# A change to a kernel

A Trainium2 kernel in raw Bass. Each change is traced through the code before it is run; then its result is given, and at the end why.

## The inputs

The reference program's inputs, by name, type and shape:

~~~text
x: float32 [8, 100, 256]
ctx_1024: float32 [8, 361, 256]
mask_Bx1x1xS2_bf1: bool [8, 1, 1, 361]
g_xattn: float32 [2]
g_ffn: float32 [2]
L0_xattn_Wq: float32 [256, 1024]
L0_xattn_Wkv: float32 [256, 2048]
L0_xattn_Wout: float32 [1024, 256]
L0_xattn_bout: float32 [256]
L0_ffn_w_ln1: float32 [256]
L0_ffn_Wq: float32 [256, 1024]
L0_ffn_Wkva: float32 [256, 64]
L0_ffn_Wkvb: float32 [32, 512]
L0_ffn_Wo: float32 [1024, 256]
L0_ffn_w_ln2: float32 [256]
L0_ffn_Wgate: float32 [256, 8]
L0_ffn_expert_bias: float32 [8]
L0_ffn_Wg: float32 [8, 256, 128]
L0_ffn_Wu: float32 [8, 256, 128]
L0_ffn_Wd: float32 [8, 128, 256]
L0_ffn_sWg: float32 [1, 256, 128]
L0_ffn_sWu: float32 [1, 256, 128]
L0_ffn_sWd: float32 [1, 128, 256]
L1_xattn_w_q: float32 [256, 256]
L1_xattn_b_q: float32 [256]
L1_xattn_w_k: float32 [256, 256]
L1_xattn_b_k: float32 [256]
L1_xattn_w_v: float32 [256, 256]
L1_xattn_b_v: float32 [256]
L1_xattn_w_o: float32 [256, 256]
L1_xattn_b_o: float32 [256]
L1_ffn_centroid: float32 [8, 256]
L1_ffn_Wg: float32 [8, 256, 684]
L1_ffn_bg: float32 [8, 684]
L1_ffn_W1: float32 [8, 256, 684]
L1_ffn_b1: float32 [8, 684]
L1_ffn_W2: float32 [8, 684, 256]
L1_ffn_b2: float32 [8, 256]
~~~

## The kernel

This version passes the check below. Parts that the changes do not touch are left out, as marked.

~~~python
from contextlib import ExitStack
import numpy as np
# ... lines 3 to 8 stand in the diff
ACT = mybir.ActivationFunctionType
AX_X = mybir.AxisListType.X
B, S, D = 8, 100, 256
KV = 361
KVE = KV + KV % 2
T = B * S
P = 128
KD = D // P
HALF = T // 2
HB = HALF // S
H0, DH0 = 16, 64
TI0 = H0 * DH0 // P
NC = -(-KV // S)
# ... lines 22 to 27 left out
CH = 121
CHS = [CH, CH, KV - 2 * CH]
NEG = -1.0e30
EPS = 1e-5
THETA = 100000.0
def program(nc, t):
    with ExitStack() as ctx:
        base = {}
        def sb(name, shape, dt=F32):
            base[name] = -(-nc.sbuf_base // 32) * 32
# ... lines 38 to 44 stand in the diff
        XC = sb("XC", [P, KD, T])
        SQ = sb("SQ", [P, KD, T])
        STD = sb("STD", [P, 2, HALF])
        CTX = sb("CTX", [P, 3, KD, KVE])
        RQ = sb("RQ", [P, 6400])
        RO = sb("RO", [P, 6400])
        RW = sb("RW", [P, 12640])
        RB = sb("RB", [P, 11400])
        WK = sb("WK", [P, 6, 400])
        IDN = sb("IDN", [P, P])
        AVG = sb("AVG", [P, P])
        HS = sb("HS", [P, TI0 * H0])
        CS = sb("CS", [P, 2, S])
        CM = sb("CM", [S, S])
# ... lines 59 to 66 left out
        RT = sb("RT", [S, 14, B * 8])
        RTC = sb("RTC", [S, 8, B])
# ... lines 69 to 73 left out
        PS = ctx.enter_context(nc.psum_tensor("PS", [P, 8, 512], F32))
        def cut(region, at, n, parts=P):
            return region[0:parts, at:at + n]
        WQ0 = cut(RW, 0, 2048).rearrange("p (k c) -> p k c", k=KD)
        WKV0 = cut(RW, 2048, 4096).rearrange("p (k c) -> p k c", k=KD)
        WOUT0 = cut(RW, 6144, 2048).rearrange("p (t c) -> p t c", t=TI0)
        PROD = cut(RW, 8192, 1200).rearrange("p (s c) -> p s c", s=3)
        VSB = cut(RW, 9392, 1200).rearrange("p (s c) -> p s c", s=3)
        PV = cut(RW, 10592, 800).rearrange("p (s c) -> p s c", s=2)
        SE = cut(RW, 11392, 1200, H0).rearrange("p (s c) -> p s c", s=3)
        SPREAD = part("SPREAD", [H0, TI0, P], "SQ", 0)
        WKV0H = part("WKV0H", [P, KD, 2 * TI0 * P], "RB", 6912)
        WKV0L = part("WKV0L", [P, KD, 2 * TI0 * P], "RW", 2048)
        CTXH = part("CTXH", [P, 3, KD, KVE], "WK", 0)
        CTXL = part("CTXL", [P, 3, KD, KVE], "CTX", 0)
        PRODH = part("PRODH", [P, 4, HALF], "XC", 0)
        PRODL = part("PRODL", [P, 4, HALF], "Y", 0)
        HSR = part("HSR", [P, TI0 * H0], "RB", 3328 + 4 * HALF)
        SEH = part("SEH", [H0, 2, HALF], "RB", 3328)
        SEL = part("SEL", [H0, 2, HALF], "RB", 3328 + 2 * HALF)
        QT0 = cut(RQ, 0, TI0 * T).rearrange("p (t c) -> p t c", t=TI0)
        OT0 = cut(RO, 0, TI0 * T).rearrange("p (t c) -> p t c", t=TI0)
        WQT = cut(RB, 0, 2048).rearrange("p (t c) -> p t c", t=8)
        GKV = cut(RB, 2048, 1024).rearrange("p (t c) -> p t c", t=8)
        WKVA = cut(RB, 3072, 256).rearrange("p (k c) -> p k c", k=KD)
        WQA = cut(RB, 3328, 2048).rearrange("p (k c) -> p k c", k=KD)
        BDV = cut(RB, 5376, 512).rearrange("p (t c) -> p t c", t=4)
        WO0 = cut(RB, 5888, 1024).rearrange("p (t c) -> p t c", t=4)
# ... lines 102 to 107 stand in the diff
        UT = cut(RO, 0, 3200).rearrange("p (t c) -> p t c", t=4)
        SMB = cut(RO, 3200, 1600, S).rearrange("p (s c) -> p s c", s=2)
        PB = cut(RO, 4800, 1600, S).rearrange("p (s c) -> p s c", s=2)
        WGU0 = cut(RW, 0, 4608).rearrange("p (w c) -> p w c", w=2 * KD)
        WD0 = cut(RW, 4608, 2304).rearrange("p (t c) -> p t c", t=E0 + 1)
        WGU0L = part("WGU0L", [P, 2 * KD, (E0 + 1) * I0], "RW", 0)
        WD0L = part("WD0L", [P, E0 + 1, D], "RW", 4608)
        WGU0H = part("WGU0H", [P, 2 * KD, (E0 + 1) * I0], "RB", 4480)
        WD0H = part("WD0H", [P, E0 + 1, D], "RB", 9088)
# ... lines 117 to 122 left out
        WGT0 = cut(RW, 6912, 16).rearrange("p (k c) -> p k c", k=KD)
        W1A = cut(RW, 6928, 2048).rearrange("p (w k c) -> p w k c", w=4, k=KD)
        MK8 = cut(RW, 8976, 722, S)
        MKB = cut(RW, 9698, 2888, S).rearrange("p (b c) -> p b c", b=B)
        QCH = part("QCH", [P, KD, T], "RQ", 0)
        QCL = part("QCL", [P, KD, T], "RQ", KD * T)
        VP = cut(RQ, 3200, 3072, CH).rearrange("p (s a c d) -> p s a c d", s=2, a=2, c=3)
        KTH = part("KTH", [P, 2, KD, KVE], "XC", 0)
        KTL = part("KTL", [P, 2, KD, KVE], "RW", 4480)
        QXH = part("QXH", [P, 2, KD, 8, S], "RO", 0)
        QXL = part("QXL", [P, 2, KD, 8, S], "RO", 3200)
# ... lines 134 to 140 stand in the diff
        CENT = cut(RW, 96, 16).rearrange("p (k c) -> p k c", k=KD)
        CENT2 = cut(RW, 112, 16).rearrange("p (k c) -> p k c", k=KD)
        CSQ = cut(RW, 144, 8, S)
        CENTSQ = cut(RW, 128, 16).rearrange("p (k c) -> p k c", k=KD)
        EXPERT = 4 * HID1 + HT1 * D
        RINGH = part("RINGH", [P, 2, EXPERT], "RW", 192)
        RINGL = part("RINGL", [P, 2, EXPERT], "RB", 0)
        SIL = WK[:, 0:3, :]
        HT = WK[:, 3:6, :]
        QS = WK[:, 0:3, :]
        SH = WK[:, 3:6, :]
        names = """ld_x ld_const ld_cols ld_wq0 ld_wkv0 ld_wout0 ld_g ld_ctx0 ld_ctx1 ld_ctx2 ld_b ld_b2
            ld_moe0 ld_c ld_mask ld_d ld_ring0 ld_ring1 st_out
# ... lines 154 to 160 stand in the diff
            c_q c_qv c_qx c_kp c_k c_ksb c_kl c_ql c_v c_vsb c_s c_max c_exp c_rec c_p c_t c_tsb c_o c_osb c_out c_outsb c_x c_mask""".split()
        sem = {n: ctx.enter_context(nc.semaphore(n)) for n in names}
        def wait(eng, name, n):
            if n > 0:
                eng.wait_ge(sem[name], n)
        def sig(ins, name, n=1):
            ins.then_inc(sem[name], n)
        def half(n):
            return slice(n * HALF, (n + 1) * HALF)
        def tok(b):
            return slice(b * S, (b + 1) * S)
        NORM = [(X, XC, "layer"), (X, Y, "layer"), (Y, XC, 0), (Y, XC, 2), (X, XC, "layer"), (X, XC, "layer")]
# ... lines 173 to 197 left out
        HEADS1 = [(ti, par, j) for ti in range(KD) for par in range(2) for j in range(4)]
# ... lines 199 to 202 left out
        def _(sp):
            def load(dst, src, name):
                sig(sp.dma_start(dst, src), name, 16)
            load(X[:, :, :], t["xT"], "ld_x")
            for dst, name in ((IDN, "ident"), (AVG, "avg"), (HS, "headsum"), (CS, "rope"), (CM, "causal"),
                              (PAR, "parity"), (RANK, "rank"), (ONES, "ones")):
                load(dst[:, :] if len(dst.shape) == 2 else dst[:, :, :], t[name], "ld_const")
# ... lines 210 to 248 left out
            wait(sp, "b_usb", 2 * B)
# ... lines 250 to 263 left out
        def _(pe):
            def mm(out, lhsT, rhs, start, stop):
                return pe.matmul(out, lhsT, rhs, start=start, stop=stop)
# ... lines 267 to 306 left out
            def keys(b):
# ... lines 308 to 310 left out
                for ti in range(TI0):
                    i = TI0 * b + ti
                    wait(pe, "a_prod", i - 1)
                    sig(project_a(PS[:, i % 2, 0:KVE], b, ti), "a_k")
                    if ti >= LAG0:
                        sim(b, ti - LAG0)
            def values(b):
                wait(pe, "spread", 1)
                wait(pe, "a_wl", 4)
                for ti in range(TI0):
                    i = TI0 * b + ti
                    wait(pe, "a_vsb", i - 1)
                    sig(project_a(PS[:, 4 + i % 2, 0:KVE], b, TI0 + ti), "a_v")
# ... lines 324 to 327 left out
                    mm(PS[:, 6 + i % 2, 0:KVE], SPREAD[:, ti, :], SEH[:, b % 2, 0:KVE], True, False)
                    sig(mm(PS[:, 6 + i % 2, 0:KVE], SPREAD[:, ti, :], SEL[:, b % 2, 0:KVE], False, True), "a_pb")
# ... lines 330 to 339 left out
            for n in range(2):
                for mo in range(KD):
                    for ti in range(TI0):
                        m = mm(PS[:, 2 * n + mo, 0:HALF], WOUT0[:, ti, mo * P:(mo + 1) * P], OT0[:, ti, half(n)],
# ... lines 344 to 346 left out
            for i in range(4):
                wait(pe, "b_wasb", i - 1)
                for ti in range(4):
                    c = i // 2
                    tq = 4 * (i % 2) + ti
                    m = mm(PS[:, 6 + i % 2, ti * P:(ti + 1) * P], WQT[:, tq, c * P:(c + 1) * P], GKV[:, tq, :], True, True)
                sig(m, "b_wa")
            for i in range(2):
                wait(pe, "b_wasb", i + 3)
                for j in range(2):
                    m = mm(PS[:, 6 + i, j * D:(j + 1) * D], BDV[:, 2 * i + j, :], WO0[:, 2 * i + j, :], True, True)
                sig(m, "b_wa")
            norm(1)
            norm(2)
            for n in range(2):
                wait(pe, "n_out", 4 + n + 1)
                wait(pe, "a_osb", 4)
                for k in range(KD):
                    m = mm(PS[:, n, 0:HALF], WKVA[:, k, :], XC[:, k, half(n)], k == 0, k == 1)
                sig(m, "b_ck")
            for b in range(B):
                for k in range(KD):
                    m = mm(PS[0:S, 2, b * LAT:(b + 1) * LAT], XC[:, k, tok(b)], WKVA[:, k, 0:LAT], k == 0, k == 1)
# ... lines 370 to 376 stand in the diff
                sig(m, "b_q")
            def qk(i):
# ... lines 379 to 392 stand in the diff
                for q in range(2):
                    wait(pe, "b_tsb", 2 * i + q - 1)
                    for x in range(4):
                        m = pe.transpose(PS[0:S, 4 + q, x * S:(x + 1) * S], PB[:, i % 2, (4 * q + x) * S:(4 * q + x + 1) * S],
                                         IDN[0:S, 0:S])
                    sig(m, "b_t")
            def mix(i):
                b, g = divmod(i, 2)
                wait(pe, "b_tsb", 2 * i + 2)
                wait(pe, "b_usb", i - 1)
                for j in range(4):
                    at = (4 * (j % 2) + j // 2) * S
# ... lines 405 to 417 stand in the diff
                    for ti in range(4):
                        m = mm(PS[:, 2 * n + mo, 0:HALF], WOA[:, ti, mo * P:(mo + 1) * P], UT[:, ti, half(n)],
                               ti == 0, ti == 3)
                    sig(m, "b_o")
            norm(3)
            def mixture(which, tiles):
                first = (0, N0)[which]
                before = (0, 2 * len(TILES0))[which]
# ... lines 426 to 430 left out
                for b in range(B):
                    out = PS[0:S, 0, b * 8:(b + 1) * 8]
                    if which == 0:
                        wait(pe, "ld_moe0", 48)
                        pairs = [(XC[:, k, tok(b)], WGT0[:, k, :]) for k in range(KD)]
                    else:
                        pairs = [(XC[:, k, tok(b)], CENT2[:, k, :]) for k in range(KD)]
                        pairs += [(SQ[:, k, tok(b)], ONES[:, 0:8]) for k in range(KD)]
                    for c, (lhsT, rhs) in enumerate(pairs):
                        m = mm(out, lhsT, rhs, c == 0, c == len(pairs) - 1)
# ... lines 441 to 450 left out
                def up(i):
                    n = i % 2
                    hi, lo = parts(i)[0]
# ... lines 454 to 456 left out
                    for c, name in enumerate(("m_g", "m_u")):
                        out = PS[0:w, 4 + c + 2 * (i % 2), 0:HALF]
                        for k in range(KD):
                            mm(out, hi[:, KD * c + k, :], XH[:, k, half(n)], k == 0, False)
                            mm(out, hi[:, KD * c + k, :], XL[:, k, half(n)], False, False)
                            m = mm(out, lo[:, KD * c + k, :], XH[:, k, half(n)], False, k == 1)
                        sig(m, name)
                def down(i):
                    n = i % 2
                    hi, lo = parts(i)[1]
                    wait(pe, "w_lo", before + 2 * (i // 2) + 2)
                    wait(pe, "m_lo", first + i + 1)
                    for mo in range(KD):
                        out, cols = PS[:, 2 * n + mo, 0:HALF], slice(mo * P, (mo + 1) * P)
                        mm(out, hi[:, cols], HTH[0:w, i % 3, :], which == 0 and i < 2, False)
                        mm(out, hi[:, cols], HTL[0:w, i % 3, :], False, False)
                        m = mm(out, lo[:, cols], HTH[0:w, i % 3, :], False, i >= count - 2)
# ... lines 474 to 483 left out
                for i in range(16):
                    e, n = divmod(i, 2)
# ... lines 486 to 488 left out
                    lhsT = ONE8[:, e:e + 1].to_broadcast([8, P])
                    mm(PS[:, i % 4, 0:HALF], lhsT, WT8H[:, half(n)], True, False)
                    sig(mm(PS[:, i % 4, 0:HALF], lhsT, WT8L[:, half(n)], False, True), "r_wb")
                for i in range(2, count + 2):
                    if i < count:
                        up(i)
                    if i == 2:
                        wait(pe, "r_wbsb", 8 * which + 8)
                        wait(pe, "r_wbdv", 8 * which + 8)
                        if which:
                            for n in range(2):
                                for mo in range(KD):
                                    mm(PS[:, 2 * n + mo, 0:HALF], B2E[:, mo * P:(mo + 1) * P], WT8[:, half(n)],
# ... lines 502 to 507 left out
            for i in range(4):
                n, mo = divmod(i, 2)
                wait(pe, "n_out", 8 + n + 1)
                wait(pe, "m_x", 4)
                for k in range(KD):
                    m = mm(PS[:, i, 0:HALF], W1A[:, 0, k, mo * P:(mo + 1) * P], XC[:, k, half(n)], k == 0, k == 1)
                sig(m, "c_q")
            def project(b, part_):
# ... lines 516 to 519 left out
                if part_ < 4:
                    m_, k = divmod(part_, KD)
                    wait(pe, "c_kl", 2 * b + m_)
                    m = mm(PS[:, 7, 0:KV], W1A[:, 1, k, m_ * P:(m_ + 1) * P], CTX[:, ci % 3, k, 0:KV], k == 0, k == 1)
# ... lines 524 to 531 left out
                for k in range(KD):
                    m = mm(PS[0:CHS[c], 7, at:at + D], CTX[:, ci % 3, k, c * CH:c * CH + CHS[c]], W1A[:, 2, k, :],
                           k == 0, k == 1)
                if c:
                    sig(m, "c_v")
            def scores(i):
                b, h = i // 16, i % 16
                if h == 0:
# ... lines 540 to 547 stand in the diff
                mm(out, q[0], k[1], False, False)
# ... lines 549 to 557 stand in the diff
                wait(pe, "c_tsb", i + 1)
                if i % 16 == 0:
                    wait(pe, "c_vsb", 4 * b + 4)
                    wait(pe, "c_osb", b)
# ... lines 562 to 568 stand in the diff
            for i in range(16 * B + MIX):
                if i < 16 * B:
                    scores(i)
                if 0 <= i - TURN < 16 * B:
                    turn_p(i - TURN)
                if i >= MIX:
                    mix_v(i - MIX)
                if i % 16 in PARTS and i // 16 + 1 < B:
# ... lines 577 to 579 left out
            for k in range(KD):
                m = mm(PS[0:S, 7, 0:8], ONES[:, 0:S], CENTSQ[:, k, :], k == 0, k == KD - 1)
            sig(m, "r_c")
            for n in range(2):
                for mo in range(KD):
                    for ti in range(KD):
                        m = mm(PS[:, 2 * n + mo, 0:HALF], W1A[:, 3, ti, mo * P:(mo + 1) * P], OT1[:, ti, half(n)],
# ... lines 587 to 591 left out
        def _(act):
# ... lines 593 to 609 left out
            def add_bias(name, first, col, gate, done, slots):
                for i in range(4):
                    n, mo = divmod(i, 2)
# ... lines 613 to 621 left out
            for i in range(2 * TI0):
                ti, n = divmod(i, 2)
                wait(act, "a_q", i + 1)
                sig(act.activation(QT0[:, ti, half(n)], PS[:, 4 + i % 2, 0:HALF], ACT.Copy, scale=DH0 ** -0.5), "a_qsb")
                if i in W_PIECES:
                    wait(act, "ld_wkv0", 16)
                    sig(act.copy(w_piece(WKV0H, W_PIECES.index(i)), w_piece(WKV0, W_PIECES.index(i))), "a_wh")
            def context_hi(b):
                wait(act, f"ld_ctx{b % 3}", 16 * (b // 3 + 1))
                wait(act, "a_v", TI0 * (b - 2))
                sig(act.copy(CTXH[:, b % 3, :, 0:KV], CTX[:, b % 3, :, 0:KV]), "a_ch")
# ... lines 633 to 636 left out
            def vcopy(b):
                wait(act, "init", 1)
                for ti in range(TI0):
# ... lines 640 to 642 left out
                    sig(act.copy(VSB[:, i % 3, 0:KV], PS[:, 4 + i % 2, 0:KV]), "a_vsb")
            def products_hi(b, tis):
                for ti in tis:
# ... lines 646 to 648 left out
                    sig(act.copy(PRODH[:, i % 4, 0:KV], PROD[:, i % 3, 0:KV]), "a_rh")
# ... lines 650 to 661 left out
            add_bias("a_out", 0, 0, 0, "a_osb", [WK[:, i, :] for i in range(4)])
            for i in range(6):
                wait(act, "b_wa", i + 1)
                if i < 4:
                    dst = WQA[:, i // 2, 512 * (i % 2):512 * (i % 2) + 512]
                    src = PS[:, 6 + i % 2, :]
                else:
                    dst = WOA[:, 2 * (i - 4):2 * (i - 4) + 2, :]
                    src = PS[:, 6 + i % 2, :].rearrange("p (t c) -> p t c", t=2)
                sig(act.copy(dst, src), "b_wasb")
            norm(1)
            norm(2)
            for n in range(2):
                wait(act, "b_ck", n + 1)
                sig(act.copy(CK[:, half(n)], PS[:, n, 0:HALF]), "b_cks")
            wait(act, "b_lt", 1)
            sig(act.copy(LT, PS[0:S, 2, 0:B * LAT].rearrange("p (b c) -> p b c", b=B)), "b_ltsb")
# ... lines 679 to 685 stand in the diff
                wait(act, "b_t", 2 * (i - 1))
                sig(act.activation(PB[:, i % 2, :], SMB[:, i % 2, :], ACT.Exp, scale=0.125), "b_exp")
            def turn_b(i):
                for q in range(2):
                    wait(act, "b_t", 2 * i + q + 1)
                    wait(act, "b_u", i - 1)
                    sig(act.copy(PT0[:, i % 2, 4 * q * S:4 * (q + 1) * S], PS[0:S, 4 + q, 0:4 * S]), "b_tsb")
            def mix_b(i):
                b, g = divmod(i, 2)
# ... lines 695 to 707 stand in the diff
                wait(act, "b_o", 4)
                for down in range(2):
                    sig(act.copy(tile_of0("high", e, down), tile_of0("raw", e, down)), "w_hi")
            def split_hi(e, m):
                wait(act, f"ld_ring{e % 2}", 48 * (e // 2 + 1))
                wait(act, "m_d", N0 + 2 * HT1 * (e - 1) if e > 1 else N0)
                if e:
                    wait(act, "c_out", 4)
                for down in range(2):
                    rows = HW1 if down else P
                    sig(act.copy(tile_of(RINGH[0:rows, e % 2, :], m, down), tile_of(RING[0:rows, e % 2, :], m, down)), "w_hi")
            def mixture(which, tiles):
# ... lines 720 to 729 left out
                for n in range(2):
                    wait(act, "n_out", (6, 10)[which] + n + 1)
                    wait(act, ("b_o", "c_out")[which], 4)
                    sig(act.copy(XH[:, :, half(n)], XC[:, :, half(n)]), "x_hi")
# ... lines 734 to 740 left out
                dst = RT[:, 0, :] if which == 0 else RTC[:, 2, :]
                sig(act.activation(dst, dst, ACT.Exp), "r_exp")
                gated(0)
                gated(1)
                for q in range(2):
                    wait(act, "r_t", 2 * which + q + 1)
                    sig(act.copy(WT8[:, half(q)], PS[0:8, 1 + q, 0:HALF]), "r_tsb")
                    wait(act, "r_tsb", 2 * which + q + 1)
                    wait(act, "r_log", which + 1)
                    sig(act.copy(WT8H[:, half(q)], WT8[:, half(q)]), "r_tsh")
                for i in range(0, 16, 2):
                    wait(act, "r_wb", 16 * which + i + 1)
                    sig(act.copy(WEB[:, i // 2, half(i % 2)], PS[:, i % 4, 0:HALF]), "r_wbsb")
                for i in range(count):
# ... lines 755 to 760 left out
                    sig(act.copy(HTH[0:w, i % 3, :], HT[0:w, i % 3, :]), "m_hi")
# ... lines 762 to 768 left out
            def copies(b, piece):
                if piece < 2:
# ... lines 771 to 775 left out
                    sig(act.activation(KTH[:, b % 2, piece, 0:KV], PS[:, 7, 0:KV], ACT.Identity,
                                       bias=COLS[:, 8 + piece:9 + piece]), "c_ksb")
                    return
                if b >= 2:
                    wait(act, "c_o", 16 * (b - 1))
                wait(act, "init", 3)
                wait(act, "c_v", 2 * b + piece - 1)
                for par in range(2):
                    if piece == 2:
                        src = PS[0:CH, 7, :].rearrange("p (c h d) -> p c h d", c=2, d=32)
                        dst = VP[:, b % 2, par, 0:2, :].rearrange("p c (h d) -> p c h d", d=32)
                        src, dst = (a[:, :, :, 16 * par:16 * par + 16] for a in (src, dst))
                    else:
                        src = PS[0:CHS[2], 7, 0:D].rearrange("p (h d) -> p h d", d=32)
                        dst = VP[0:CHS[2], b % 2, par, 2, :].rearrange("p (h d) -> p h d", d=32)
                        src, dst = (a[:, :, 16 * par:16 * par + 16] for a in (src, dst))
                    sig(act.copy(dst, src), "c_vsb")
            def exp_c(i):
                wait(act, "c_max", i + 1)
                wait(act, "c_t", i + 1 - NPC)
                wait(act, "c_rec", i - 5)
                sig(act.activation(PC[:, i % NPC, 0:KV], SMK[:, i % 4, :], ACT.Exp, bias=SM1[:, 0, i % 6:i % 6 + 1],
# ... lines 798 to 805 stand in the diff
                if i > TURN:
                    turn_c(i - TURN - 1)
                if i < 16 * B:
                    exp_c(i)
                if i % 16 == 12 and i // 16 < HT1:
                    split_hi(0, i // 16)
                if i == 16 * HT1:
                    wait(act, "ld_d", 32)
# ... lines 814 to 817 left out
            add_bias("c_out", 0, 2, 1, "c_outsb", [WK[:, i, :] for i in range(4)])
            norm(5)
            mixture(1, TILES1)
        @block.gpsimd
        def _(pool):
            sig(pool.memset(VSB, 0.0), "init")
            for i in range(TI0 * B):
                wait(pool, "a_rh", i + 1)
# ... lines 826 to 831 stand in the diff
            wait(pool, "c_ql", 4)
            for b in range(B):
                for mo in range(KD):
                    if b >= 2:
                        wait(pool, "c_s", 16 * (b - 1))
                    one = PAR[:, :].unsqueeze(2).to_broadcast([P, 8, S])
                    for dst, src in ((QXH, QCH), (QXL, QCL)):
                        q = src[:, mo, tok(b)].unsqueeze(1).to_broadcast([P, 8, S])
                        sig(pool.tensor_tensor(dst[:, b % 2, mo, :, :], q, one, ALU.mult), "c_qx")
        @block.vector
        def _(dve):
            chain = [0]
            def link(ins):
                chain[0] += 1
                ins.then_inc(sem["chained"], 1)
                dve.wait_ge(sem["chained"], chain[0])
            def norm(i):
                src, dst, kind = NORM[i]
                for n in range(2):
                    if kind == "layer":
                        li = LAYER[i]
                        wait(dve, "n_mean", 2 * li + n + 1)
                        mean = PS[:, 4 + n, 0:HALF].unsqueeze(1).to_broadcast([P, KD, HALF])
                        sig(dve.tensor_tensor(XC[:, :, half(n)], src[:, :, half(n)], mean, ALU.subtract), "n_xc")
                for n in range(2):
                    wait(dve, "n_rstd", 2 * i + n + 1)
                    if kind == "layer":
                        wait(dve, "n_xc", 2 * LAYER[i] + n + 1)
                        rstd = STD[:, n, :].unsqueeze(1).to_broadcast([P, KD, HALF])
                        sig(dve.tensor_tensor(dst[:, :, half(n)], XC[:, :, half(n)], rstd, ALU.mult), "n_out")
                    else:
                        for k in range(KD):
                            ins = dve.scalar_tensor_tensor(XC[:, k, half(n)], src[:, k, half(n)],
                                                           COLS[:, kind + k:kind + k + 1], STD[:, n, :],
                                                           ALU.mult, ALU.mult)
# ... lines 867 to 869 left out
            dve.memset(PS[:, 0:2, KV:HALF], 0.0)
            dve.memset(PS[:, 6:8, KV:HALF], 0.0)
            sig(dve.memset(PS[0:H0, 2:4, KV:HALF], NEG), "tails")
            wait(dve, "init", 1)
            zeros = VSB[:, 0, 0:3 * KD].rearrange("p (s k c) -> p s k c", s=3, k=KD)
            sig(dve.tensor_copy(CTXH[:, :, :, KV:KVE], zeros), "pads")
            sig(dve.tensor_copy(CTXL[:, :, :, KV:KVE], zeros), "pads")
            wait(dve, "gates", 1)
            wait(dve, "ld_cols", 64)
            for i in range(4):
                gate, col = i // 2, (4, 12)[i // 2] + i % 2
                sig(dve.tensor_tensor(GB[:, i:i + 1], COLS[:, col:col + 1], TG[:, gate:gate + 1], ALU.mult), "gate_bias")
# ... lines 882 to 885 left out
            sig(dve.tensor_copy(SPREAD.rearrange("p t (a d) -> p (t a) d", d=DH0),
                                IDN[0:H0, 0:H0].unsqueeze(2).to_broadcast([H0, H0, DH0])), "spread")
            sig(dve.tensor_scalar(PRODL[:, :, KV:KVE], VSB[:, 0, 0:4].unsqueeze(2), 0.0, None, ALU.add), "pads")
# ... lines 889 to 909 left out
            def softmax_a(b, step):
# ... lines 911 to 915 left out
                elif step == 1:
                    top = SM0[:, 0, :].unsqueeze(1).to_broadcast([H0, NC, S])
                    wait(dve, "a_pl", b)
                    sig(dve.tensor_tensor(e, s.rearrange("p (c i) -> p c i", c=NC), top, ALU.subtract), "a_sub")
                elif step == 2:
                    wait(dve, "a_exp", b + 1)
                    link(dve.tensor_reduce(SM0[:, 1, :], SE[:, 0, :].rearrange("p (c i) -> p i c", c=NC), AX_X, ALU.add))
                elif step == 3:
                    link(dve.reciprocal(SM0[:, 2, :], SM0[:, 1, :]))
                elif step == 4:
                    inv = SM0[:, 2, :].unsqueeze(1).to_broadcast([H0, NC, S])
                    sig(dve.tensor_tensor(SE[:, 1, :].rearrange("p (c i) -> p c i", c=NC), e, inv, ALU.mult), "a_p")
# ... lines 928 to 931 left out
                else:
                    wait(dve, "a_ph", b + 1)
                    sig(dve.tensor_tensor(SEL[:, b % 2, :], SE[:, 1, :], SEH[:, b % 2, :], ALU.subtract), "a_pl")
            def weigh(b):
                for ti in range(TI0):
# ... lines 937 to 942 left out
                    sig(dve.tensor_tensor(PV[:, i % 2, :], PS[:, 6 + i % 2, 0:HALF], VSB[:, i % 3, :], ALU.mult), "a_pv")
                    wait(dve, "a_pv", i + 1)
                    sig(dve.tensor_reduce(OT0[:, ti, tok(b)], PV[:, i % 2, :].rearrange("p (c i) -> p i c", c=NC),
                                          AX_X, ALU.add), "a_red")
# ... lines 947 to 958 left out
            def add_to_x(name, done):
                for i in range(4):
                    n, mo = divmod(i, 2)
                    wait(dve, name, i + 1)
                    sig(dve.tensor_tensor(X[:, mo, half(n)], X[:, mo, half(n)], WK[:, i, :], ALU.add), done)
            add_to_x("a_osb", "a_x")
            norm(1)
            wait(dve, "n_out", 4)
            norm(2)
            for n in range(2):
                wait(dve, "b_cks", n + 1)
                co = CS[:, 0, :].unsqueeze(1).to_broadcast([P, HB, S])
                si = CS[:, 1, :].unsqueeze(1).to_broadcast([P, HB, S])
                v = lambda a: a.rearrange("p (b i) -> p b i", b=HB)
# ... lines 973 to 1006 stand in the diff
                sig(dve.tensor_tensor(Y[:, mo, half(n)], PS[:, i, 0:HALF], Y[:, mo, half(n)], ALU.add), "b_y")
            norm(3)
            def router(which):
                def v(i):
                    return RT[:, i, :].rearrange("p (b e) -> p b e", b=B)
                def wide(a):
                    return a.unsqueeze(2).to_broadcast([S, B, 8])
                wait(dve, "r_log", which + 1)
                ps = PS[0:S, 0, 0:B * 8].rearrange("p (b e) -> p b e", b=B)
                if which == 0:
                    link(dve.tensor_tensor(v(0), ps, EB[:, :].unsqueeze(1).to_broadcast([S, B, 8]), ALU.add))
                    link(dve.tensor_reduce(RTC[:, 0, :], v(0), AX_X, ALU.max))
                    sig(dve.tensor_tensor(v(0), v(0), wide(RTC[:, 0, :]), ALU.subtract), "r_logx")
                    wait(dve, "r_exp", 1)
                else:
                    link(dve.tensor_tensor(v(0), ps, CSQ.unsqueeze(1).to_broadcast([S, B, 8]), ALU.add))
                    sig(dve.tensor_scalar(RT[:, 0, :], RT[:, 0, :], 1e-12, None, ALU.max), "r_logx")
                    wait(dve, "r_exp", 2)
                for c in range(2):
                    src, top, one = (v(0), v(3))[c], RTC[:, 3 + c, :], v(1 + 3 * c)
                    link(dve.tensor_reduce(top, src, AX_X, ALU.max))
                    link(dve.tensor_tensor(v(5), src, wide(top), ALU.is_equal))
                    link(dve.tensor_tensor(v(5), v(5), RANK[:, :].unsqueeze(1).to_broadcast([S, B, 8]), ALU.mult))
                    link(dve.tensor_reduce(RTC[:, 5, :], v(5), AX_X, ALU.max))
                    link(dve.tensor_tensor(one, v(5), wide(RTC[:, 5, :]), ALU.is_equal))
                    if c == 0:
                        link(dve.scalar_tensor_tensor(RT[:, 3, :], RT[:, 1, :], NEG, RT[:, 0, :], ALU.mult, ALU.add))
                if which == 0:
                    link(dve.tensor_tensor(RTC[:, 5, :], RTC[:, 3, :], RTC[:, 4, :], ALU.add))
                    link(dve.reciprocal(RTC[:, 6, :], RTC[:, 5, :]))
                    link(dve.tensor_tensor(v(5), v(1), v(4), ALU.add))
                    link(dve.tensor_tensor(v(5), v(5), v(0), ALU.mult))
                    sig(dve.tensor_tensor(v(13), v(5), wide(RTC[:, 6, :]), ALU.mult), "r_w")
                else:
                    sig(dve.tensor_tensor(RTC[:, 2, :], RTC[:, 4, :], RTC[:, 3, :], ALU.subtract), "r_logx")
                    wait(dve, "r_exp", 3)
                    link(dve.tensor_scalar(RTC[:, 5, :], RTC[:, 2, :], 1.0, None, ALU.add))
                    link(dve.reciprocal(RTC[:, 6, :], RTC[:, 5, :]))
                    link(dve.tensor_tensor(RTC[:, 2, :], RTC[:, 2, :], RTC[:, 6, :], ALU.mult))
                    link(dve.tensor_tensor(v(1), v(1), wide(RTC[:, 6, :]), ALU.mult))
                    link(dve.tensor_tensor(v(4), v(4), wide(RTC[:, 2, :]), ALU.mult))
                    sig(dve.tensor_tensor(v(13), v(1), v(4), ALU.add), "r_w")
            def split_lo0(e):
                for down in range(2):
                    wait(dve, "w_hi", 2 * e + down + 1)
                    sig(dve.tensor_tensor(tile_of0("low", e, down), tile_of0("raw", e, down), tile_of0("high", e, down),
                                          ALU.subtract), "w_lo")
            def split_lo(e, m):
                for down in range(2):
                    rows = HW1 if down else P
                    wait(dve, "w_hi", 2 * (E0 + 1) + 2 * (HT1 * e + m) + down + 1)
                    raw = tile_of(RING[0:rows, e % 2, :], m, down)
                    hi = tile_of(RINGH[0:rows, e % 2, :], m, down)
                    sig(dve.tensor_tensor(tile_of(RINGL[0:rows, e % 2, :], m, down), raw, hi, ALU.subtract), "w_lo")
            def mixture(which, tiles):
# ... lines 1062 to 1093 left out
                for i in range(count):
# ... lines 1095 to 1098 left out
                    if which == 1 or i < ROUTED0:
# ... lines 1100 to 1103 left out
                        sig(dve.tensor_tensor(h, h, WEB[0:w, e, half(n)], ALU.mult), "m_hw")
# ... lines 1105 to 1111 left out
                for i in range(4):
                    n, mo = divmod(i, 2)
                    wait(dve, "m_d", first + 2 * len(tiles) - 1 + n)
                    ps, x = PS[:, i, 0:HALF], X[:, mo, half(n)]
                    if which == 0:
                        link(dve.tensor_tensor(Y[:, mo, half(n)], ps, Y[:, mo, half(n)], ALU.add))
                        sig(dve.scalar_tensor_tensor(x, Y[:, mo, half(n)], TG[:, 2:3], x, ALU.mult, ALU.add), "m_x")
                    else:
                        sig(dve.scalar_tensor_tensor(x, ps, TG[:, 3:4], x, ALU.mult, ALU.add), "m_x")
# ... lines 1121 to 1123 left out
            link(dve.tensor_copy(MKB.rearrange("p b c -> p (b c)"), MK8.bitcast(U8)))
            sig(dve.tensor_scalar(MKB.rearrange("p b c -> p (b c)"), MKB.rearrange("p b c -> p (b c)"),
                                  -NEG, NEG, ALU.mult, ALU.add), "c_mask")
            for i in range(4):
                n, mo = divmod(i, 2)
                wait(dve, "c_q", i + 1)
                bias = COLS[:, 6 + mo:7 + mo]
                sig(dve.tensor_scalar(QCH[:, mo, half(n)], PS[:, i, 0:HALF], bias, None, ALU.add), "c_qv")
                wait(dve, "c_qv", i + 1)
                sig(dve.scalar_tensor_tensor(QCL[:, mo, half(n)], PS[:, i, 0:HALF], bias, QCH[:, mo, half(n)],
                                             ALU.add, ALU.subtract), "c_ql")
            for a in (KTH, KTL):
                sig(dve.tensor_scalar(a[:, :, :, KV:KVE].rearrange("p s m c -> p (s m c)"), AVG[:, 0:4], 0.0, None,
                                      ALU.mult), "c_kp")
            def keys_lo(b, ti):
                wait(dve, "c_ksb", 2 * b + ti + 1)
                if b >= 2:
                    wait(dve, "c_s", 16 * (b - 1))
                sig(dve.scalar_tensor_tensor(KTL[:, b % 2, ti, 0:KV], PS[:, 7, 0:KV], COLS[:, 8 + ti:9 + ti],
                                             KTH[:, b % 2, ti, 0:KV], ALU.add, ALU.subtract), "c_kl")
            keys_lo(0, 0)
            keys_lo(0, 1)
            wait(dve, "c_mask", 1)
            def top(i):
# ... lines 1148 to 1154 stand in the diff
                sig(dve.reciprocal(SM1[:, 2, i % 6:i % 6 + 1], SM1[:, 1, i % 6:i % 6 + 1]), "c_rec")
                wait(dve, "c_rec", i + 1)
                if i == 0:
                    wait(dve, "init", 3)
                sig(dve.tensor_scalar(PC[:, i % NPC, 0:KV], PC[:, i % NPC, 0:KV], SM1[:, 2, i % 6:i % 6 + 1], None,
                                      ALU.mult), "c_p")
            def outs(b):
                wait(dve, "c_o", 16 * (b + 1))
                for ti in range(KD):
                    ins = dve.tensor_scalar(OT1[:, ti, tok(b)], PS[:, 6, ti * S:(ti + 1) * S],
                                            COLS[:, 10 + ti:11 + ti], None, ALU.add)
                sig(ins, "c_osb")
            for i in range(16 * B + MIX + 1):
                if i >= 16 + MIX and (i - MIX) % 16 == 0:
                    outs((i - MIX) // 16 - 1)
# ... lines 1170 to 1173 left out
                if i < 16 * B:
                    top(i)
# ... lines 1176 to 1195 left out
def kernel(**inputs):
# ... lines 1197 to 1200 left out
    def rows(w):
# ... lines 1202 to 1205 left out
    arrays["xT"] = rows(a["x"].reshape(T, D).T)
    arrays["ctxT"] = np.ascontiguousarray(a["ctx_1024"].transpose(2, 0, 1).reshape(KD, P, B, KV).transpose(1, 2, 0, 3))
    arrays["mask"] = np.ascontiguousarray(a["mask_Bx1x1xS2_bf1"].reshape(B * KV)).view(np.uint8)
# ... lines 1209 to 1212 left out
    for ti in range(TI0):
# ... lines 1214 to 1237 left out
    for h in range(16):
        lo = 64 * (h % 2)
# ... lines 1240 to 1270 left out
~~~

## The check

Each version is built for the chip and then run in the instruction-level simulator with its race detector on. The run must end, and the outputs must be finite and agree with the reference within bounds. A version can fail by a data race, a semaphore race, a deadlock, NaN or inf, wrong values, a read of memory that it has not written, or a refusal by the build. The simulator fills memory that was never written with NaN and refuses most reads of bytes that still belong to an earlier tile.

## Change 1, to the kernel above

~~~diff
--- before.py
+++ after.py
@@ -3,6 +3,7 @@
 import concourse.bass as bass
 from concourse import mybir
 F32 = mybir.dt.float32
+BF16 = mybir.dt.bfloat16
 F32R = mybir.dt.float32r
 U8 = mybir.dt.uint8
 ALU = mybir.AluOpType
@@ -38,7 +39,7 @@
             return ctx.enter_context(nc.sbuf_tensor(name, shape, dt))
         def part(name, shape, region, at):
             return nc.alloc_sbuf_tensor_at(name, shape, F32R, offset=base[region] + 4 * at)
-        TURN, MIX = 4, 6
+        TURN, MIX = 4, 8
         NPC = TURN + 3
         X = sb("X", [P, KD, T])
         Y = sb("Y", [P, KD, T])
@@ -102,6 +103,9 @@
         WOA = cut(RB, 6912, 1024).rearrange("p (t c) -> p t c", t=4)
         CK = cut(RB, 7936, 800)
         CK2 = cut(RB, 8736, 800)
+        CKM = cut(RB, 0, 1600).rearrange("p (a c) -> p a c", a=2)
+        CMB = cut(RB, 1600, S // 2, S).bitcast(BF16)
+        IDNB = cut(RB, 1600 + S // 2, S // 2, S).bitcast(BF16)
         PT0 = cut(RB, 9536, 1600, S).rearrange("p (s c) -> p s c", s=2)
         LT = cut(RB, 11136, 256, S).rearrange("p (b c) -> p b c", b=B)
         QP = QT0
@@ -134,7 +138,7 @@
         SMK = SQ[:, :, :].rearrange("p k c -> p (k c)")[0:S, 0:4 * KV].rearrange("p (s c) -> p s c", s=4)
         OT1 = Y
         PC = cut(RB, 8544, NPC * 3 * CH, S).rearrange("p (s c) -> p s c", s=NPC)
-        PTC = WK[0:CH, 0:3, 0:3 * S]
+        PTC = WK[0:CH, 0:4, 0:3 * S]
         WEB = cut(RQ, 0, E1 * T).rearrange("p (e c) -> p e c", e=E1)
         RING = RB[:, 0:2 * (4 * HID1 + HT1 * D)].rearrange("p (s c) -> p s c", s=2)
         BIAS1 = cut(RW, 0, 2 * E1 * HT1, HW1)
@@ -154,7 +158,7 @@
             init pads heads tails spread chained gates gate_bias
             n_mean n_xc n_sq n_var n_ln n_rstd n_out
             a_q a_qsb a_wh a_wl a_ch a_cl a_ph a_pl a_rh a_rl a_k a_prod a_sim a_smx a_sub a_exp a_p a_pb a_v a_vsb a_pv a_red a_out a_osb a_x
-            b_wa b_wasb b_ck b_cksb b_cks b_ckr b_lt b_ltsb b_q b_qsb b_qs b_qr b_s b_sm b_exp b_p b_t b_tsb b_u b_usb
+            b_wa b_wasb b_ck b_cksb b_cks b_ckr b_lt b_ltsb b_ckm b_mask b_q b_qsb b_qs b_qc b_qr b_s b_sm b_exp b_p b_t b_tsb b_u b_usb
             b_o b_y
             r_in r_log r_logx r_exp r_w r_t r_tsb r_tsh r_tsl r_wb r_wbsb r_wbdv r_sqx r_c r_csq r_one
             m_g m_u m_sil m_h m_hw m_hi m_lo m_d m_x x_hi x_lo w_hi w_lo
@@ -370,7 +374,7 @@
             sig(m, "b_lt")
             wait(pe, "b_wasb", 6)
             for i in range(16):
-                tq, n = divmod(i, 2)
+                n, tq = divmod(i, 8)
                 wait(pe, "b_qsb", i - 3)
                 for k in range(KD):
                     m = mm(PS[:, 4 + i % 4, 0:HALF], WQA[:, k, tq * P:(tq + 1) * P], XC[:, k, half(n)], k == 0, k == 1)
@@ -379,14 +383,17 @@
                 b, g = divmod(i, 2)
                 if i == 0:
                     wait(pe, "b_ltsb", 1)
-                    wait(pe, "b_cksb", 2)
+                    wait(pe, "b_ckm", 2)
+                    wait(pe, "b_cksb", 4)
+                    wait(pe, "b_mask", 2)
                     wait(pe, "b_qr", 16)
                 wait(pe, "b_sm", i - 1)
-                for x in range(4):
-                    for par in range(2):
-                        lo = slice(64 * par, 64 * par + 64)
-                        m = mm(PS[0:S, 2 * (i % 2) + par, x * S:(x + 1) * S], QP[lo, 4 * g + x, tok(b)],
-                               CK[lo, tok(b)], True, True)
+                for par in range(2):
+                    bank = 2 * (i % 2) + par
+                    mm(PS[0:S, bank, 0:4 * S], IDNB, CMB.unsqueeze(1).to_broadcast([S, 4, S]), True, False)
+                    for x in range(4):
+                        m = mm(PS[0:S, bank, x * S:(x + 1) * S], QP[:, 4 * g + x, tok(b)], CKM[:, par, tok(b)],
+                               False, x == 3)
                 sig(m, "b_s")
             def turn(i):
                 wait(pe, "b_p", i + 1)
@@ -405,13 +412,13 @@
                     rhs = PT0[:, i % 2, at:at + 3 * S].rearrange("p (x c) -> p x c", c=S)[:, 0:3:2, :]
                     m = mm(PS[32 * j:32 * j + 32, 6 + i % 2, 0:2 * S], LT[:, b, :], rhs, True, True)
                 sig(m, "b_u")
-            for i in range(2 * B + 2):
+            for i in range(2 * B + 3):
                 if i < 2 * B:
                     qk(i)
-                if 1 <= i <= 2 * B:
-                    turn(i - 1)
-                if i >= 2:
-                    mix(i - 2)
+                if 2 <= i < 2 * B + 2:
+                    turn(i - 2)
+                if i >= 3:
+                    mix(i - 3)
             wait(pe, "b_usb", 2 * B)
             for n in range(2):
                 for mo in range(KD):
@@ -540,8 +547,8 @@
                     wait(pe, "c_kp", 2)
                     wait(pe, "c_kl", 2 * b + 2)
                     wait(pe, "c_qx", 2 * KD * (b + 1))
-                wait(pe, "c_max", i - 3)
-                out, ti = PS[0:S, i % 4, 0:KVE], h // 8
+                wait(pe, "c_max", i - 2)
+                out, ti = PS[0:S, i % 3, 0:KVE], h // 8
                 q = [a[:, b % 2, ti, h % 8, :] for a in (QXH, QXL)]
                 k = [a[:, b % 2, ti, :] for a in (KTH, KTL)]
                 mm(out, q[0], k[0], True, False)
@@ -549,9 +556,9 @@
                 sig(mm(out, q[1], k[0], False, True), "c_s")
             def turn_p(i):
                 wait(pe, "c_p", i + 1)
-                wait(pe, "c_tsb", i - 1)
+                wait(pe, "c_tsb", i - 2)
                 for c in range(3):
-                    m = pe.transpose(PS[0:CH, 4 + i % 2, c * S:(c + 1) * S], PC[:, i % NPC, c * CH:(c + 1) * CH], IDN[0:S, 0:S])
+                    m = pe.transpose(PS[0:CH, 3 + i % 3, c * S:(c + 1) * S], PC[:, i % NPC, c * CH:(c + 1) * CH], IDN[0:S, 0:S])
                 sig(m, "c_t")
             def mix_v(i):
                 b, (ti, par, j) = i // 16, HEADS1[i % 16]
@@ -562,7 +569,7 @@
                 for c in range(3):
                     at = ti * P + 32 * j
                     m = mm(PS[32 * j:32 * j + 32, 6, ti * S:(ti + 1) * S], VP[0:CHS[c], b % 2, par, c, at:at + 32],
-                           PTC[0:CHS[c], i % 3, c * S:(c + 1) * S], par == 0 and c == 0, par == 1 and c == 2)
+                           PTC[0:CHS[c], i % 4, c * S:(c + 1) * S], par == 0 and c == 0, par == 1 and c == 2)
                 sig(m, "c_o")
             for part_ in range(7):
                 project(0, part_)
@@ -679,7 +686,8 @@
             wait(act, "a_x", 4)
             for i in range(16):
                 wait(act, "b_q", i + 1)
-                wait(act, "b_qs", 2 * (i - 2))
+                wait(act, "b_qs", i - 2)
+                wait(act, "b_qc", i - 2)
                 sig(act.copy(QS[:, i % 3, :], PS[:, 4 + i % 4, 0:HALF]), "b_qsb")
             def exp_b(i):
                 wait(act, "b_sm", i + 1)
@@ -695,13 +703,13 @@
                 wait(act, "b_u", i + 1)
                 sig(act.copy(UT[:, 2 * g:2 * g + 2, tok(b)],
                              PS[:, 6 + i % 2, 0:2 * S].rearrange("p (t c) -> p t c", t=2)), "b_usb")
-            for i in range(2 * B + 2):
+            for i in range(2 * B + 3):
                 if i < 2 * B:
                     exp_b(i)
-                if 1 <= i <= 2 * B:
-                    turn_b(i - 1)
-                if i >= 2:
-                    mix_b(i - 2)
+                if 2 <= i < 2 * B + 2:
+                    turn_b(i - 2)
+                if i >= 3:
+                    mix_b(i - 3)
             norm(3)
             def split_hi0(e):
                 wait(act, "ld_moe0", 48)
@@ -798,8 +806,8 @@
                                    scale=-1.0, accum_out=SM1[:, 1, i % 6:i % 6 + 1]), "c_exp")
             def turn_c(i):
                 wait(act, "c_t", i + 1)
-                wait(act, "c_o", i - 2)
-                sig(act.copy(PTC[:, i % 3, :], PS[0:CH, 4 + i % 2, 0:3 * S]), "c_tsb")
+                wait(act, "c_o", i - 3)
+                sig(act.copy(PTC[:, i % 4, :], PS[0:CH, 3 + i % 3, 0:3 * S]), "c_tsb")
             for piece in range(4):
                 copies(0, piece)
             for i in range(16 * B + TURN + 1):
@@ -826,6 +834,16 @@
                 wait(pool, "a_sim", i - 3)
                 low, raw, high = PRODL[:, i % 4, 0:KV], PROD[:, i % 3, 0:KV], PRODH[:, i % 4, 0:KV]
                 sig(pool.tensor_tensor(low, raw, high, ALU.subtract), "a_rl")
+            wait(pool, "b_wasb", 6)
+            sig(pool.memset(CKM[64:P, 0, :], 0.0), "b_ckm")
+            sig(pool.memset(CKM[0:64, 1, :], 0.0), "b_ckm")
+            wait(pool, "b_ckm", 2)
+            for i in range(16):
+                n, tq = divmod(i, 8)
+                wait(pool, "b_qsb", i + 1)
+                v = lambda a: a.rearrange("p (b i) -> p b i", b=HB)
+                co = CS[:, 0, :].unsqueeze(1).to_broadcast([P, HB, S])
+                sig(pool.tensor_tensor(v(QP[:, tq, half(n)]), v(QS[:, i % 3, :]), co, ALU.mult), "b_qc")
             wait(pool, "m_x", 4)
             sig(pool.memset(PC[:, :, KV:3 * CH], 0.0), "init")
             sig(pool.memset(VP, 0.0), "init")
@@ -973,34 +991,42 @@
                 link(dve.stream_shuffle(CK2[:, half(n)], CK[:, half(n)], [q ^ 1 for q in range(32)]))
                 link(dve.tensor_tensor(v(CK2[:, half(n)]), v(CK2[:, half(n)]), si, ALU.mult))
                 link(dve.tensor_tensor(v(CK[:, half(n)]), v(CK[:, half(n)]), co, ALU.mult))
-                sig(dve.tensor_tensor(CK[:, half(n)], CK[:, half(n)], CK2[:, half(n)], ALU.add), "b_cksb")
+                for par in range(2):
+                    rows = slice(64 * par, 64 * par + 64)
+                    sig(dve.tensor_tensor(CKM[rows, par, half(n)], CK[rows, half(n)], CK2[rows, half(n)], ALU.add),
+                        "b_cksb")
+            wait(dve, "b_wasb", 6)
+            sig(dve.tensor_copy(CMB, CM[:, :]), "b_mask")
+            sig(dve.tensor_copy(IDNB, IDN[0:S, 0:S]), "b_mask")
             for i in range(16):
-                tq, n = divmod(i, 2)
+                n, tq = divmod(i, 8)
                 wait(dve, "b_qsb", i + 1)
-                v = lambda a: a.rearrange("p (b i) -> p b i", b=HB)
                 dst = QP[:, tq, half(n)]
                 wait(dve, "b_qr", i - 2)
                 sig(dve.stream_shuffle(SH[:, i % 3, :], QS[:, i % 3, :], [q ^ 1 for q in range(32)]), "b_qs")
-                sig(dve.tensor_tensor(v(dst), v(QS[:, i % 3, :]), co, ALU.mult), "b_qs")
-                wait(dve, "b_qs", 2 * i + 1)
+                wait(dve, "b_qs", i + 1)
                 link(dve.tensor_tensor(v(SH[:, i % 3, :]), v(SH[:, i % 3, :]), si, ALU.mult))
+                wait(dve, "b_qc", i + 1)
                 sig(dve.tensor_tensor(dst, dst, SH[:, i % 3, :], ALU.add), "b_qr")
-            for i in range(2 * B):
+            def shift_b(i):
                 wait(dve, "b_s", i + 1)
+                s = PS[0:S, 2 * (i % 2):2 * (i % 2) + 2, 0:4 * S].rearrange("p a (x c) -> p a x c", x=4)
+                o4 = SMB[:, i % 2, :].rearrange("p (a x c) -> p a x c", a=2, x=4)
+                top = RTC[:, 0, :].rearrange("p (a x) -> p a x", a=2)
+                link(dve.tensor_reduce(top, s, AX_X, ALU.max))
                 wait(dve, "b_exp", i - 1)
-                s = PS[0:S, 2 * (i % 2):2 * (i % 2) + 2, 0:4 * S].rearrange("p a (x c) -> p a x c", x=4)
-                o = SMB[:, i % 2, :]
-                o4 = o.rearrange("p (a x c) -> p a x c", a=2, x=4)
-                o3 = o.rearrange("p (h c) -> p h c", h=8)
-                mask = CM[:, :].unsqueeze(1).unsqueeze(1).to_broadcast([S, 2, 4, S])
-                link(dve.tensor_tensor(o4, s, mask, ALU.add))
-                link(dve.tensor_reduce(RTC[:, 0, :], o3, AX_X, ALU.max))
-                sig(dve.tensor_tensor(o3, o3, RTC[:, 0, :].unsqueeze(2).to_broadcast([S, 8, S]), ALU.subtract), "b_sm")
+                sig(dve.tensor_tensor(o4, s, top.unsqueeze(3).to_broadcast([S, 2, 4, S]), ALU.subtract), "b_sm")
+            def divide_b(i):
                 wait(dve, "b_exp", i + 1)
                 p3 = PB[:, i % 2, :].rearrange("p (h c) -> p h c", h=8)
                 link(dve.tensor_reduce(RTC[:, 1, :], p3, AX_X, ALU.add))
                 link(dve.reciprocal(RTC[:, 2, :], RTC[:, 1, :]))
                 sig(dve.tensor_tensor(p3, p3, RTC[:, 2, :].unsqueeze(2).to_broadcast([S, 8, S]), ALU.mult), "b_p")
+            for i in range(2 * B + 1):
+                if i < 2 * B:
+                    shift_b(i)
+                if i:
+                    divide_b(i - 1)
             for i in range(4):
                 n, mo = divmod(i, 2)
                 wait(dve, "b_o", i + 1)
@@ -1148,7 +1174,7 @@
                 b = i // 16
                 wait(dve, "c_s", i + 1)
                 wait(dve, "c_exp", i - 3)
-                sig(dve.tensor_tensor_reduce(SMK[:, i % 4, :], PS[0:S, i % 4, 0:KV], MKB[:, b, :], -0.25, -2.0 * NEG,
+                sig(dve.tensor_tensor_reduce(SMK[:, i % 4, :], PS[0:S, i % 3, 0:KV], MKB[:, b, :], -0.25, -2.0 * NEG,
                                              ALU.add, ALU.min, SM1[:, 0, i % 6:i % 6 + 1]), "c_max")
             def over(i):
                 wait(dve, "c_exp", i + 1)
~~~

### Trace

1. Hunks in order.
 - `BF16` is added. `MIX` goes 6→8, with `TURN` 4 and `NPC` 7 unchanged.
 - New views in RB: `CKM` at words 0–1599, `CMB` 1600–1649, `IDNB` 1650–1699 (100 rows).
 - `PTC` goes from 3 to 4 slots of WK.
 - New semaphores: `b_ckm`, `b_mask`, `b_qc`.
 - PE: query order is `n, tq`. `qk` becomes a bf16 mask matmul plus four full-height matmuls per bank. Turn and mix lag by 2 and 3.
 - PE stage C: scores use banks 0–2, transposes 3–5, and `PTC` is indexed `i % 4`.
 - ACT: QS waits are changed, the stage B lags follow, and `turn_c` uses four slots.
 - Pool: two memsets of CKM and 16 cosine products.
 - DVE: CKM adds, two bf16 copies, a shorter rope loop, and `shift_b`/`divide_b` split and staggered. `top` reads bank `i % 3`.

2. CKM, CMB and IDNB lie over WQT (RB 0–2047). Could a write pass the PE reads of WQT? Pool and the DVE copies have `wait(..., "b_wasb", 6)`, and ACT's copies follow `b_wa`. The CKM adds follow `b_cks` from ACT, which had already waited for `b_wa` 6. GKV starts at 2048 and is untouched. The later ring users of low RB are loaded in left-out lines; the printed `wait(sp, "b_usb", 2 * B)` stands ahead of part of them.

3. Is all of CKM written before the read? Rows 0–63 of par 0 and 64–127 of par 1 come from DVE, two per half, four `b_cksb` in all. The other halves come from Pool, two `b_ckm`. PE waits for 4 and 2. The four blocks are disjoint, and partition starts 0 and 64 agree among CK, CK2 and CKM. Zero rows times finite QP rows add zero, so each full-height product equals the old 64-row one.

4. Mask operands: 50 fp32 words bitcast to bf16 give [100, 100], starting at bytes 6400 and 6600 of RB, aligned. The rhs is [100, 4, 100], 400 columns inside one bank, output fp32. `IDNB.T @ CMB` gives CM in its own orientation. CM's values are built in left-out lines; a bound like NEG stays finite in bf16, and rounding a masking constant does not matter. The zeros are exact.

5. Accumulation: the mask matmul has start True over columns 0–399 of bank `2*(i%2)+par`. The four that follow have start False on 100 columns each. The Trainium skill (PSUM page) says such a write adds where the bit is set; the first write set all of them. Only one group is open per bank.

6. Rope queries. PE, Pool and DVE all decode `n, tq = divmod(i, 8)`; ACT only uses `i`. At i=3 ACT overwrites QS slot 0 after `b_qs` 1 (shuffle 0) and `b_qc` 1 (Pool product 0). `b_qs` now rises once per trip, so `b_qs, i + 1` is right. DVE adds into dst after `b_qc` i+1, and the linked sine product precedes it. At i=15 it needs `b_qc` 16, which Pool reaches. The SH slot is guarded by `b_qr, i - 2`. The names `v` and `co` survive from the CK loop in the DVE function, with HB=4; Pool defines its own.

7. Pool's first write of QP falls on QT0. `b_qsb` 1 follows ACT's `a_x` 4, so stage A's readers are over. Pool has no printed wait for CS, but the same chain runs through DVE, which read constants before; the exact `ld_const` wait is left out.

8. Stage B pipeline.
 - Trip 0: qk(0), shift(0), exp(0).
 - Trip 1: qk(1) without a wait, shift(1), divide(0) after `b_exp` 1.
 - Trip 2: qk(2) needs `b_sm` 1. PE turn(0) needs `b_p` 1. ACT exp(2) needs `b_t` 2, which is turn(0), then turn_b(0).
 - Trip 8: turn(6) needs `b_p` 7 and `b_tsb` 11 then 12, from turn_b(5) in ACT trip 7. mix(5) needs `b_tsb` 12.
 - Last: PE trip 18 runs mix(15); ACT trip 18 mix_b(15); DVE trip 16 divide(15).

 No cycle appears. PB slot i%2 is rewritten only after turn(i-2), SMB only after `b_exp, i - 1`, and the score banks only after `b_sm, i - 1`, which fires after both PSUM reads.

9. RTC row 0: shift(0)'s subtract reads it, and shift(1)'s reduce overwrites it. No wait on `b_sm` lies between, since `b_s` 2 does not depend on it. Is this a race? It is write-after-read on one engine. The skill's VectorE page says the next op does not start until the pipe empties, but warns that this does not make read-after-write safe, and that an op that is not held starts earlier. The case here is only write-after-read: the subtract takes its operands in FIFO order ahead of the reduce. The reduce also gives its first maximum only after a run of 100 inputs. Later shifts have `divide_b`'s links between. How the detector treats the adjacent pair is not settled by any text, so some risk stays.

10. The reduce reads [S,2,4,S] over banks 2(i%2) and the next, and writes [S,2,4]. The subtract has one PSUM input and one SBUF input, both legal. Head order stays `(a x)`, as SMB had.

11. Stage C rings. scores(3) reuses bank 0 after `c_max` 1. turn_p(3) reuses bank 3 after `c_tsb` 1. turn_c(4) reuses PTC slot 0 after `c_o` 1. All are exact. Bank 3 held a `c_q` result, which DVE released by `c_ql` 4, reached through `c_qx` before scores(0). The PC slot is guarded by `c_t, i + 1 - NPC`, which is unaffected by MIX. PTC slot 3 covers HT's first slot, whose readers end before `m_x` 4. `c_out` may take bank 3, since mix_v(127) waited for `c_tsb` 128.

12. Does MIX 8 close a cycle? turn_c(j) in ACT trip j+5 needs mix_v(j-4), PE trip j+4. That trip needs `c_max` j+2, `c_p` j+1 and `c_tsb` j-2, all resting on earlier ACT trips. outs(b) in DVE trip 16b+24 needs mix_v(16b+15), PE trip 16b+23. mix_v(16b+16) in PE trip 16b+24 then needs `c_osb` b+1, which that outs gives.

13. Value copies for batch b wait for `c_o` 16(b-1), now met in PE trip 16(b-1)+7 instead of +5. A cycle would need the last value part projected before h=7; `PARTS` is left out. In the same trip `mix_v` precedes the projection, and seven parts spread over 16 trips put the last value part late.

14. Weighing: every new producer has a matching count, and all ring distances agree with their waits. The riskiest new access is the CKM/CMB overlay on WQT, closed by `b_wasb` 6 and the `b_cks` chain. What remains open is the RTC pair on DVE and the unseen `PARTS`; neither shows a printed fault. The forecast is that the version should pass.

Verdict before the run: it passes the check (chance of passing: 77 in 100).

### Result

The version failed with a data race.

~~~text
RaceCondition: Single-core race (core 0)
WRITE(RTC) without proper synchronization with prior op READ(RTC) which is DVE instruction #351, but this WRITE is only synchronized with DVE instructions through #350.
Prior Instruction I-11093 : DVE TensorTensor wait:S[chained]>=47 out=[dt.float32@RO_set+3200:[[6400, 100], [1, 800]]] in=[dt.float32@PS_set:[[4096, 100], [512, 2], [1, 400]], dt.float32@RTC_set:[[64, 100], [1, 8], [0, 100]]] op=AluOpType.subtract  update:S[b_sm]++1
Current Instruction I-11095 : DVE TensorReduce wait:S[b_s]>=2 out=[dt.float32@RTC_set:[[64, 100], [1, 8]]] in=[dt.float32@PS_set+1024:[[4096, 100], [512, 2], [100, 4], [1, 100]]] op=AluOpType.max axis=AxisListType.X  update:S[chained]++1
~~~

## Trying a fix

Step 9 named this pair: I-11093 is `shift_b(0)`'s subtract reading RTC row 0, and I-11095 is `shift_b(1)`'s reduce overwriting it. A repair must supply a DVE wait on `b_sm` before the reduce; later shifts are already covered by `divide_b`'s links.

~~~diff
--- before.py
+++ after.py
@@ -1010,4 +1010,5 @@
                 sig(dve.tensor_tensor(dst, dst, SH[:, i % 3, :], ALU.add), "b_qr")
             def shift_b(i):
+                wait(dve, "b_sm", i)
                 wait(dve, "b_s", i + 1)
                 s = PS[0:S, 2 * (i % 2):2 * (i % 2) + 2, 0:4 * S].rearrange("p a (x c) -> p a x c", x=4)
~~~

`wait(dve, "b_sm", i)` makes each reduce follow the previous subtract, which alone produces count i. That subtract depends only on `b_exp, i - 2` and the linked maximum, so no cycle arises. RTC rows 1 and 2 stay ordered by the links. The main risk is stage C, perhaps not yet reached by the failed run: `MIX` 8 against the left-out `PARTS` and the value copies' `c_o` wait. A pass remains likely. Chance of passing: 85 in 100.

The patched version passed the check.

The run confirms that `wait(dve, "b_sm", i)` closes the reported pair; the patched version was not run on a chip. It cures the fault, giving up only the chance of the second reduce starting before the first subtract finishes. Later waits add no order beyond the links. "A repair must supply a DVE wait on `b_sm`" is too strong: alternating between two free RTC rows is another place to mend.

## Why change 1 failed

The rule comes from the message: a DVE write needs a wait or an explicit drain covering an earlier DVE read of the same bytes; queue order is not enough. Before the change, the same-trip `wait(dve, "b_exp", i + 1)` protected the row, because `exp_b(i)` waits for the subtract.

Harm on a chip is unclear and not run: the Trainium skill's Vector page measures stale data only for a read after a write.

The trace in hindsight. Step 9 found the exact pair and the missing wait: "`b_s` 2 does not depend on it". It then let the pair pass because "the subtract takes its operands in FIFO order ahead of the reduce". That assumed queue order counts as synchronization, and that the reduce's 100-input delay is a guard. Neither is a semaphore.

The printed DVE code hinted otherwise, though mostly with reads after writes. `link` waits after each such instruction even between neighbours on the one queue, and `n_xc`, `c_qv` and `c_rec` are awaited on DVE itself.

Step 14's "neither shows a printed fault" is therefore false.

To carry over. When a per-trip DVE loop is split and staggered, check the prologue trip where the second half is absent. A scratch row reused by the next trip needs a wait or an explicit drain covering its last reader, or a second row, even when both instructions are on DVE.
